# A change to a kernel

A Trainium2 kernel in Tile for eight cores. Each change is traced through the code before it is run; then its result is given, and at the end why.

## The inputs

From the reference program:

~~~python
kernel_name = 'mk_decoder_postln_d1_seqx_r4_4b40fe'
~~~

The reference program's inputs, by name, type and shape, before any split over the cores:

~~~text
x: bfloat16 [4, 1024, 256]
ctx_1024: bfloat16 [4, 64, 256]
L0_attn_Wq: bfloat16 [256, 256]
L0_attn_bq: bfloat16 [256]
L0_attn_Wk: bfloat16 [256, 256]
L0_attn_bk: bfloat16 [256]
L0_attn_Wv: bfloat16 [256, 256]
L0_attn_bv: bfloat16 [256]
L0_attn_Wo: bfloat16 [256, 256]
L0_attn_bo: bfloat16 [256]
L0_xattn_Wq: bfloat16 [256, 256]
L0_xattn_bq: bfloat16 [256]
L0_xattn_Wkv: bfloat16 [512, 256]
L0_xattn_bkv: bfloat16 [512]
L0_xattn_Wo: bfloat16 [256, 256]
L0_xattn_bo: bfloat16 [256]
L0_ffn_ln1_w: bfloat16 [256]
L0_ffn_ln1_b: bfloat16 [256]
L0_ffn_w_qkv: bfloat16 [256, 768]
L0_ffn_w_proj: bfloat16 [256, 256]
L0_ffn_ln2_w: bfloat16 [256]
L0_ffn_ln2_b: bfloat16 [256]
L0_ffn_gate_w: bfloat16 [256, 8]
L0_ffn_gate_b: bfloat16 [8]
L0_ffn_w1: bfloat16 [8, 256, 1024]
L0_ffn_w2: bfloat16 [8, 1024, 256]
~~~

## The kernel

This version passes the check below. Parts that the changes do not touch are left out, as marked.

~~~python
from contextlib import ExitStack
import numpy as np
import ml_dtypes
import concourse.bass as bass
from concourse import mybir
from concourse.libnrt import PhysicalAddress, get_dma_mask_from_physical, logical_to_physical_core_id
F32 = mybir.dt.float32
BF = mybir.dt.bfloat16
I32 = mybir.dt.int32
I16 = mybir.dt.int16
ALU = mybir.AluOpType
ACT = mybir.ActivationFunctionType
AX = mybir.AxisListType
ET = mybir.EngineType
PSUM = bass.MemoryType.PSUM
EPS = 1e-5
MAGIC = 1.5 * 2.0 ** 29
NS = 1024
BLK = 64
NBLK = 15
def input_shard_spec():
    b = (("core_a", "core_b"), None, None)
    return {
        "x": b,
        "ctx_1024": b,
        "L0_attn_Wq": (None, "hbm"),
        "L0_attn_Wk": (None, "hbm"),
        "L0_attn_bq": ("hbm",),
        "L0_attn_bk": ("hbm",),
    }
def dft_tables():
    s = np.arange(512)[:, None].astype(np.float64)
    g = np.arange(256)[None, :].astype(np.float64)
    w = 2 * np.pi / NS
    ev = np.concatenate([np.cos(w * 2 * g * s), np.sin(w * 2 * g * s)], axis=1)
    ev[:, 256] = (-1.0) ** np.arange(512)
    od = np.concatenate([np.cos(w * (2 * g + 1) * s), np.sin(w * (2 * g + 1) * s)], axis=1)
    evi = ev.T * (2.0 / NS)
    evi[0] *= 0.5
    evi[256] *= 0.5
    odi = od.T * (2.0 / NS)
    return [np.ascontiguousarray(t).astype(ml_dtypes.bfloat16) for t in (ev, od, evi, odi)]
def cap(t, off, dims):
    a = t[:]
    return bass.AP(tensor=a.tensor, offset=a.offset + off, ap=[tuple(a.ap[0])] + [tuple(d) for d in dims])
def pair_send(tc, cc, dst, slot, src_of):
    n = None
    for arm in tc.SwitchCoreId([ET.Pool], n=128):
        r = arm.logical % 8
        peer = logical_to_physical_core_id(arm.logical - r + (r ^ 1), arm.node_id_4, trn_type="TRN2")
        mask = get_dma_mask_from_physical(arm.pa.phys, peer)
        pa = PhysicalAddress.from_phys(peer)
        cc.remote_dma(dst, src_of(r), remote_sem=cc.sems[slot], pid=pa.pnc, routing_id=pa.rid, dma_engine_mask=mask)
        k = bin(mask).count("1")
        assert n in (None, k)
        n = k
    return n
def kernel(tc, ins, outs):
    nc = tc.nc
    out = outs[0]
    I = {k.replace("L0_", ""): v for k, v in ins.items()}
    x, ctx = I["x"], I["ctx_1024"]
    GROUP = [list(range(8))]
    PAIRS = [[0, 1], [2, 3], [4, 5], [6, 7]]
    def const(arr, name):
        return nc.inline_tensor(np.ascontiguousarray(arr), name=name)
    tE, tO, tEi, tOi = dft_tables()
# ... lines 68 to 75 left out
    fc = np.concatenate([
        (e8[None, :] <= e8[:, None]).astype(np.float32).reshape(-1),
        (8 - e8).astype(np.float32),
        np.tile(BLK * e8, (8, 1)).astype(np.float32).reshape(-1),
# ... lines 80 to 94 left out
    cst = es.enter_context(tc.tile_pool(name="cst", bufs=1))
    big = es.enter_context(tc.tile_pool(name="big", bufs=1))
    work = es.enter_context(tc.tile_pool(name="work", bufs=2))
    lnp = es.enter_context(tc.tile_pool(name="lnp", bufs=4))
    es1 = ExitStack()
    s1 = es1.enter_context(tc.tile_pool(name="s1", bufs=1))
    XN = s1.tile([128, 8, 256], BF, name="XN")
    nc.sync.dma_start(out=XN[:], in_=x[0].rearrange("(k p) c -> p k c", p=128))
    TE = s1.tile([128, 4, 512], BF, name="TE")
    nc.scalar.dma_start(out=TE[:], in_=cE[:, :].rearrange("(k p) f -> p k f", p=128))
    TO = s1.tile([128, 4, 512], BF, name="TO")
    nc.sync.dma_start(out=TO[:], in_=cO[:, :].rearrange("(k p) f -> p k f", p=128))
    WQK = cst.tile([128, 2, 256], BF, name="WQK")
    nc.scalar.dma_start(out=WQK[:, :, 0:128], in_=I["attn_Wq"][:, :].rearrange("(k p) f -> p k f", p=128))
    nc.scalar.dma_start(out=WQK[:, :, 128:256], in_=I["attn_Wk"][:, :].rearrange("(k p) f -> p k f", p=128))
    bqk = cst.tile([1, 256], BF, name="bqk")
    nc.scalar.dma_start(out=bqk[:, 0:128], in_=I["attn_bq"][None, :])
    nc.scalar.dma_start(out=bqk[:, 128:256], in_=I["attn_bk"][None, :])
    TEI = s1.tile([128, 4, 512], BF, name="TEI")
    nc.sync.dma_start(out=TEI[:], in_=cEi[:, :].rearrange("(k p) f -> p k f", p=128))
    TOI = s1.tile([128, 4, 512], BF, name="TOI")
    nc.sync.dma_start(out=TOI[:], in_=cOi[:, :].rearrange("(k p) f -> p k f", p=128))
    CB = cst.tile([128, 384], BF, name="CB")
    nc.sync.dma_start(out=CB[:], in_=c_bf[:, :])
    ident, Lst, BDm = CB[:, 0:128], CB[:, 128:256], CB[:, 256:384]
    CF = cst.tile([128, 402], F32, name="CF")
# ... lines 121 to 128 left out
    WV = s1.tile([128, 2, 2, 128], BF, name="WV")
    WO = s1.tile([128, 2, 256], BF, name="WO")
    rows = s1.tile([16, 128], BF, name="rows")
# ... lines 132 to 141 left out
    brow = cst.tile([1, 5, 256], BF, name="brow")
# ... lines 143 to 147 left out
    X16 = s1.tile([16, 256], BF, name="X16")
    nc.sync.dma_start(out=X16[:], in_=x[0, 0:16, :])
    CTX = s1.tile([64, 256], BF, name="CTX")
    nc.sync.dma_start(out=CTX[:], in_=ctx[0])
    XW = s1.tile([128, 2, 256], BF, name="XW")
    nc.sync.dma_start(out=XW[:], in_=I["xattn_Wq"][:, :].rearrange("(k p) c -> p k c", p=128))
    XKV = s1.tile([128, 4, 256], BF, name="XKV")
    nc.sync.dma_start(out=XKV[:], in_=I["xattn_Wkv"][:, :].rearrange("(k p) c -> p k c", p=128))
    XO = s1.tile([128, 2, 256], BF, name="XO")
    nc.sync.dma_start(out=XO[:], in_=I["xattn_Wo"][:, :].rearrange("(k p) c -> p k c", p=128))
    XR = cst.tile([128, 4, 256], BF, name="XR")
    for par in range(2):
# ... lines 160 to 163 left out
    WQKV = cst.tile([128, 2, 768], BF, name="WQKV")
    nc.sync.dma_start(out=WQKV[:], in_=I["ffn_w_qkv"][:, :].rearrange("(k p) c -> p k c", p=128))
    WP = cst.tile([128, 2, 256], BF, name="WP")
    nc.sync.dma_start(out=WP[:], in_=I["ffn_w_proj"][:, :].rearrange("(k p) c -> p k c", p=128))
    GW = cst.tile([128, 2, 8], BF, name="GW")
    nc.sync.dma_start(out=GW[:], in_=I["ffn_gate_w"][:, :].rearrange("(k p) c -> p k c", p=128))
    W1 = big.tile([128, 8, 2, 1024], BF, name="W1")
    W2 = big.tile([128, 8, 8, 256], BF, name="W2")
# ... lines 172 to 174 left out
    ones_r = cst.tile([1, 512], BF, name="ones_r")
    nc.vector.memset(ones_r[:], 1.0)
    ones_f = cst.tile([1, 128], F32, name="ones_f")
    nc.vector.memset(ones_f[:], 1.0)
    ones_b = cst.tile([128, 128], BF, name="ones_b")
    nc.gpsimd.memset(ones_b[:], 1.0)
    ones_bf32 = cst.tile([128, 128], F32, name="ones_bf32")
    nc.gpsimd.memset(ones_bf32[:], 1.0)
    dc = cst.tile([1, 128], BF, name="dc")
    nc.vector.memset(dc[:], 0.0)
    nc.vector.memset(dc[:, 0:1], float(NS))
    nhalf = cst.tile([128, 4], F32, name="nhalf")
    nc.gpsimd.memset(nhalf[:], -0.5)
    zero8 = cst.tile([128, 8], F32, name="zero8")
    nc.gpsimd.memset(zero8[:], 0.0)
    neg1 = cst.tile([128, 1], F32, name="neg1")
    nc.gpsimd.memset(neg1[:], -1.0)
    epsc = cst.tile([128, 2], F32, name="epsc")
    nc.gpsimd.memset(epsc[:, 0:1], EPS)
    nc.gpsimd.memset(epsc[:, 1:2], EPS * EPS)
    slot_i = cst.tile([128, NBLK * BLK], I16, name="slot_i")
    nc.gpsimd.iota(slot_i[:], pattern=[[1, NBLK * BLK]], base=0, channel_multiplier=0, allow_small_or_imprecise_dtypes=True)
    o_all = big.tile([128, 8, 4, 256], BF, name="o_all")
    sw_in = cst.tile([128, 512], BF, name="sw_in")
    xn_in = cst.tile([128, 2, 512], BF, name="xn_in")
    warm = cst.tile([128, 512], BF, name="warm")
    nc.vector.memset(warm[:], 0.0)
    U = s1.tile([128, 4, 256], BF, name="U")
    V = s1.tile([128, 4, 256], BF, name="V")
    nc.vector.tensor_tensor(out=U[:], in0=XN[:, 0:4, :], in1=XN[:, 4:8, :], op=ALU.add)
    nc.vector.tensor_tensor(out=V[:], in0=XN[:, 0:4, :], in1=XN[:, 4:8, :], op=ALU.subtract)
    sA = s1.tile([128, 1024], BF, name="sA")
    sB = s1.tile([128, 1024], BF, name="sB")
    with ExitStack() as st:
        p1 = st.enter_context(tc.tile_pool(name="p1", bufs=2, space=PSUM))
        wps = p1.tile([128, 512], F32, name="wps", bufs=1)
        for _ in range(10):
            nc.tensor.matmul(wps[:], lhsT=warm[:, 0:128], rhs=warm[:], start=True, stop=True)
        XF = [s1.tile([128, 2, 512], BF, name=f"XF{t}") for t in range(2)]
        for t, (src, tab) in enumerate(((U, TE), (V, TO))):
            for cc in range(2):
                ps = p1.tile([128, 512], F32, name="psx")
# ... lines 217 to 222 left out
        PF = []
        for t in range(2):
            q = p1.tile([128, 4, 256], F32, name="psq")
# ... lines 226 to 231 left out
            ks = s1.tile([128, 4, 128], F32, name="ks")
            nc.scalar.copy(out=ks[:], in_=q[:, :, 128:256])
            t12 = s1.tile([128, 4, 128], F32, name="t12")
            nc.vector.tensor_tensor(out=t12[:], in0=q[:, :, 0:128], in1=ks[:], op=ALU.mult)
            t3 = s1.tile([128, 2, 128], F32, name="t3")
            nc.vector.tensor_tensor(out=t3[:], in0=q[:, 2:4, 0:128], in1=ks[:, 0:2, :], op=ALU.mult)
            t4 = s1.tile([128, 2, 128], F32, name="t4")
            nc.vector.tensor_tensor(out=t4[:], in0=q[:, 0:2, 0:128], in1=ks[:, 2:4, :], op=ALU.mult)
            pf = work.tile([128, 4, 128], BF, name="pf")
# ... lines 241 to 246 left out
        for t, tab in enumerate((TEI, TOI)):
            ps = p1.tile([128, 512], F32, name="psx")
# ... lines 249 to 251 left out
        babs = s1.tile([128, 512], F32, name="babs")
        nc.scalar.activation(out=babs[:], in_=ab[1][:], func=ACT.Abs)
        hi = s1.tile([128, 512], F32, name="hi")
        nmx = work.tile([128, 1], F32, name="nmx")
        nc.vector.tensor_tensor_reduce(out=hi[:], in0=ab[0][:], in1=babs[:], scale=-1.0, scalar=3.0e38, op0=ALU.add, op1=ALU.min, accum_out=nmx[:])
        lo = s1.tile([128, 512], F32, name="lo")
        nc.vector.tensor_tensor(out=lo[:], in0=ab[0][:], in1=babs[:], op=ALU.subtract)
        sm = work.tile([128, 2], F32, name="sm")
        for q_, (src, sc) in enumerate(((hi, -1.0), (lo, 1.0))):
            nc.scalar.activation(out=cap(sA, 2 * q_, [(4, 256), (1, 2)]), in_=src[:].rearrange("p (a b) -> p a b", b=2), func=ACT.Exp, scale=sc, bias=nmx[:], accum_out=sm[:, q_:q_ + 1])
        rs = cst.tile([128, 1], F32, name="rs")
    cols = cst.tile([128, 16], F32, name="cols")
    Mw = cst.tile([128, 2, 256], BF, name="Mw")
    WqT = cst.tile([128, 2, 256], BF, name="WqT")
    WkvT = cst.tile([128, 2, 512], BF, name="WkvT")
    WoT = cst.tile([128, 2, 256], BF, name="WoT")
    KB = cst.tile([128, 2, 8, 64], BF, name="KB")
    VB = cst.tile([128, 8, 34], BF, name="VB")
    GWf = cst.tile([128, 2, 8], F32, name="GWf")
    gbf = cst.tile([1, 8], F32, name="gbf")
    colb = cst.tile([128, 2], BF, name="colb")
    qkb = cst.tile([128, 4], F32, name="qkb")
    bob = cst.tile([128, 256], F32, name="bob")
    bvp = cst.tile([1, 256], BF, name="bvp")
    GWs = cst.tile([128, 2, 8], F32, name="GWs")
    nc.gpsimd.tensor_copy(out=GWf[:], in_=GW[:])
    nc.gpsimd.tensor_copy(out=gbf[:], in_=brow[:, 3, 0:8])
    gbc = cst.tile([128, 8], F32, name="gbc")
    GH = cst.tile([128, 2, 16], BF, name="GH")
    with ExitStack() as st:
        pp = st.enter_context(tc.tile_pool(name="pp", bufs=1, space=PSUM))
        def tr(dst, src, parts):
            ps = pp.tile([128, 128], BF, name="ptr", bufs=2)
            n_ = src.shape[1]
            nc.tensor.transpose(ps[:n_, :parts], src, ident[:parts, :parts])
            nc.scalar.copy(out=dst, in_=ps[:n_, :parts])
        tr(cols[:, 0:16], rows[:, :], 16)
        nc.scalar.copy(out=colb[:], in_=cols[:, 8:10])
        pgb = pp.tile([128, 512], F32, name="pm", bufs=1)
# ... lines 291 to 297 left out
        gcs = work.tile([128, 8], F32, name="gcs")
        nc.scalar.mul(out=gcs[:], in_=pgb[:, 8:16], mul=1.0 / 256)
        for c in range(2):
            nc.gpsimd.tensor_tensor(out=GWs[:, c, :], in0=GWs[:, c, :], in1=gcs[:], op=ALU.subtract)
            nc.gpsimd.tensor_copy(out=GH[:, c, 0:8], in_=GWs[:, c, :])
            nc.gpsimd.tensor_tensor(out=GH[:, c, 8:16], in0=GWs[:, c, :], in1=GH[:, c, 0:8], op=ALU.subtract)
        nc.gpsimd.tensor_tensor(out=rs[:], in0=sm[:, 0:1], in1=sm[:, 1:2], op=ALU.add)
        nc.gpsimd.tensor_tensor(out=rs[:], in0=rs[:], in1=neg1[:], op=ALU.pow)
        pbo = pp.tile([128, 512], F32, name="pm", bufs=1)
        nc.tensor.matmul(pbo[:, 0:256], lhsT=ones_r[:, 0:128], rhs=brow[:, 2, :], start=True, stop=True)
        nc.scalar.copy(out=bob[:], in_=pbo[:, 0:256])
        xT16 = cst.tile([128, 2, 16], BF, name="xT16")
        for c in range(2):
            tr(xT16[:, c, :], X16[:, c * 128:(c + 1) * 128], 16)
        ctxT = cst.tile([128, 2, 2, 64], BF, name="ctxT")
# ... lines 313 to 320 left out
        for a in range(2):
            ps = pp.tile([128, 512], F32, name="pm", bufs=1)
            for c in range(2):
                nc.tensor.matmul(ps[:, 0:16], lhsT=WV[:, c, a, :], rhs=xT16[:, c, :], start=(c == 0), stop=(c == 1))
            vT = work.tile([128, 16], F32, name="vT")
            nc.scalar.activation(out=vT[:], in_=ps[:, 0:16], func=ACT.Identity, bias=cols[:, 4 + a:5 + a])
            bd = work.tile([128, 8, 16], BF, name="bd")
            nc.gpsimd.tensor_tensor(out=bd[:], in0=BDm.rearrange("p (h i) -> p h i", h=8), in1=vT[:, None, :].to_broadcast([128, 8, 16]), op=ALU.mult)
            ps2 = pp.tile([128, 512], F32, name="pm", bufs=1)
            nc.tensor.matmul(ps2[:, 0:256], lhsT=bd[:].rearrange("p h i -> p (h i)"), rhs=WO[:, a, :], start=True, stop=True)
            if a == 0:
                nc.scalar.mul(out=Mw[:, a, :], in_=ps2[:, 0:256], mul=rs[:, 0:1])
            else:
                nc.scalar.copy(out=Mw[:, a, :], in_=ps2[:, 0:256])
        for f in range(2):
            ps = pp.tile([128, 512], F32, name="pm", bufs=1)
            for c in range(2):
                nc.tensor.matmul(ps[:, 0:64], lhsT=WkvT[:, c, f * 128:(f + 1) * 128], rhs=ctxT[:, c, 0, :], start=(c == 0), stop=(c == 1))
            kT = work.tile([128, 64], BF, name="kT")
            nc.scalar.activation(out=kT[:], in_=ps[:, 0:64], func=ACT.Identity, bias=cols[:, 2 + f:3 + f])
            nc.gpsimd.tensor_scalar(out=kT[:], in0=kT[:], scalar1=0.25, scalar2=1.0, op0=ALU.mult, op1=ALU.mult)
            nc.gpsimd.tensor_tensor(out=KB[:, f], in0=kT[:, None, :].to_broadcast([128, 8, 64]), in1=BDm.rearrange("p (h i) -> p h i", h=8)[:, :, 0:1].to_broadcast([128, 8, 64]), op=ALU.mult)
        ps = pp.tile([128, 512], F32, name="pm", bufs=1)
        for c in range(2):
            nc.tensor.matmul(ps[:, 0:256], lhsT=ctxT[:, c].rearrange("p d k -> p (d k)"), rhs=WkvT[:, c, 256:512], start=(c == 0), stop=False)
        nc.tensor.matmul(ps[:, 0:256], lhsT=ones_r[:, 0:128], rhs=brow[:, 1, :], start=False, stop=True)
        nc.gpsimd.memset(VB[:], 0.0)
        nc.gpsimd.memset(VB[0:64, :, 16:17], 1.0)
# ... lines 349 to 352 left out
        psb = pp.tile([128, 16], F32, name="psb", bufs=1)
# ... lines 354 to 360 left out
        bvc = work.tile([128, 2], BF, name="bvc")
        nc.scalar.copy(out=bvc[:], in_=psb[:, 8:10])
        ps = pp.tile([128, 512], F32, name="pm", bufs=1)
# ... lines 364 to 366 left out
        for c in range(2):
            nc.gpsimd.tensor_scalar(out=WQKV[:, c, :], in0=WQKV[:, c, :], scalar1=cols[:, 6 + c:7 + c], scalar2=1.0, op0=ALU.mult, op1=ALU.mult)
    nc.gpsimd.memset(o_all[:], 0.0)
    cur, nxt = sA, sB
    def stage(o, i0, i1, omax, omin):
        nc.vector.tensor_tensor(out=cap(nxt, *omax), in0=cap(cur, *i0), in1=cap(cur, *i1), op=ALU.max)
        nc.vector.tensor_tensor(out=cap(nxt, *omin), in0=cap(cur, *i0), in1=cap(cur, *i1), op=ALU.min)
    def uniform(base, n, s):
        a = (base, [(2 * s, n // (2 * s)), (1, s)])
        b = (base + s, [(2 * s, n // (2 * s)), (1, s)])
        stage(None, a, b, a, b)
# ... lines 378 to 397 left out
    o0 = nxt[:, bass.ds(h_v * 512, 512)]
    nc.vector.tensor_tensor(out=o0, in0=cap(cur, *a), in1=cap(cur, *b), op=ALU.max)
    o1 = nxt[:, bass.ds(512 - h_v * 512, 512)]
    nc.vector.tensor_tensor(out=o1, in0=cap(cur, *a), in1=cap(cur, *b), op=ALU.min)
    cur, nxt = nxt, cur
    sends = None
    for base in (512, 0):
        c0, n0 = cur, nxt
        a = (base, [(2, 256)])
        b = (base + 1, [(2, 256)])
        nc.vector.tensor_tensor(out=cap(n0, *a), in0=cap(c0, *a), in1=cap(c0, *b), op=ALU.max)
        nc.vector.tensor_tensor(out=cap(n0, *b), in0=cap(c0, *a), in1=cap(c0, *b), op=ALU.min)
        c0, n0 = n0, c0
        for bit in range(7, -1, -1):
# ... lines 412 to 414 left out
            if bit == 0:
                n0 = cst.tile([128, 512], BF, name=f"srt{base}")
                oa = (0, a[1])
                ob = (s, b[1])
            else:
                oa, ob = a, b
            nc.vector.tensor_tensor(out=cap(n0, *oa), in0=cap(c0, *a), in1=cap(c0, *b), op=ALU.max)
            nc.vector.tensor_tensor(out=cap(n0, *ob), in0=cap(c0, *a), in1=cap(c0, *b), op=ALU.min)
            c0, n0 = n0, c0
        if base == 512:
            theirs = cst.tile([128, 512], BF, name="theirs")
            nc.scalar.mul(out=theirs[:], in_=c0[:], mul=rs[:, 0:1])
        else:
            mine = c0
    with tc.collective(replica_groups=GROUP, alternate_barrier_sems=True, shared_outs=[sw_in[:]], sems=1) as cc:
        n = pair_send(tc, cc, sw_in[:], 0, lambda r: theirs[:])
        cc.wait_inc(cc.sems[0], n, acquire=[sw_in[:]])
    es1.close()
    def ln_stats(src, twice=False):
        k = 2 if twice else 1
        b6 = lnp.tile([128, 6], F32, name="b6")
        nc.vector.bn_stats(out=b6[:], in_=src)
        mv = lnp.tile([128, 2], F32, name="mv")
        nc.vector.bn_aggr(out=mv[:], in_=b6[:])
        lnv = lnp.tile([128, 2], F32, name="lnv")
        nc.scalar.activation(out=lnv[:, 0:1], in_=mv[:, 1:2], func=ACT.Ln, bias=epsc[:, 0:1])
        if twice:
            nc.scalar.activation(out=lnv[:, 1:2], in_=mv[:, 1:2], func=ACT.Ln, scale=1.0 + EPS, bias=epsc[:, 1:2])
        rstd = lnp.tile([128, 2], F32, name="rstd")
        nc.scalar.activation(out=rstd[:, 0:k], in_=lnv[:, 0:k], func=ACT.Exp, scale=-0.5)
        return mv, rstd
    def ln_apply_act(dst, src, mv, rstd):
        nmr = lnp.tile([128, 1], F32, name="nmr")
        nc.vector.scalar_tensor_tensor(out=nmr[:], in0=mv[:, 0:1], scalar=-1.0, in1=rstd[:, 0:1], op0=ALU.mult, op1=ALU.mult)
        nc.scalar.activation(out=dst, in_=src, func=ACT.Identity, scale=rstd[:, 0:1], bias=nmr[:])
    def ln_apply(dst, src, mv, rstd, i=0):
        nc.vector.tensor_scalar(out=dst, in0=src, scalar1=mv[:, 0:1], scalar2=rstd[:, i:i + 1], op0=ALU.subtract, op1=ALU.mult)
    x2 = cst.tile([128, 4, 256], F32, name="x2")
    xnT = cst.tile([128, 2, 512], BF, name="xnT")
    es2 = ExitStack()
    s2 = es2.enter_context(tc.tile_pool(name="s2", bufs=1))
    x1 = s2.tile([128, 4, 256], F32, name="x1")
    x1T = s2.tile([128, 2, 512], BF, name="x1T")
    qT = s2.tile([128, 2, 512], BF, name="qT")
    T4 = range(4)
    def rows_of(i):
        return slice(i * 128, (i + 1) * 128)
    with ExitStack() as st:
        p2 = st.enter_context(tc.tile_pool(name="p2", bufs=4, space=PSUM))
        wk = st.enter_context(tc.tile_pool(name="wk", bufs=4))
        def bank(dt=F32):
            return p2.tile([128, 512 if dt == F32 else 1024], dt, name="bk")
        def heat(n, src=None):
            ps = bank()
            for _ in range(n):
                w_ = src.shape[-1]
                nc.tensor.matmul(ps[:, 0:w_], lhsT=warm[:, 0:128], rhs=src[:], start=True, stop=True)
        heat(5, theirs)
        po = [bank() for _ in T4]
        for i in T4:
            o = po[i][:, 0:256]
            nc.tensor.matmul(o, lhsT=ident, rhs=XR[:, i, :], start=True, stop=False)
            nc.tensor.matmul(o, lhsT=ones_r[:, 0:128], rhs=brow[:, 0, :], start=False, stop=False)
        for i in T4:
            nc.tensor.matmul(po[i][:, 0:256], lhsT=sw_in[:, rows_of(i)], rhs=Mw[:, 1, :], start=False, stop=False)
        for i in T4:
            nc.tensor.matmul(po[i][:, 0:256], lhsT=mine[:, rows_of(i)], rhs=Mw[:, 0, :], start=False, stop=True)
        x1b = []
        for i in T4:
            o = po[i][:, 0:256]
            mv, rstd = ln_stats(o)
            t = wk.tile([128, 256], BF, name="x1b")
            ln_apply(t[:], o, mv, rstd)
            x1b.append(t)
            ln_apply_act(x1[:, i, :], o, mv, rstd)
            nc.gpsimd.tensor_tensor(out=x1[:, i, :], in0=x1[:, i, :], in1=bob[:], op=ALU.add)
        for i in T4:
            pt = bank(BF)
            for c in range(2):
                nc.tensor.transpose(pt[:, c * 128:(c + 1) * 128], x1b[i][:, c * 128:(c + 1) * 128], ident)
            nc.scalar.copy(out=x1T[:, :, rows_of(i)], in_=pt[:, 0:256].rearrange("p (c t) -> p c t", c=2))
        for i in T4:
            ps = bank()
            for f in range(2):
                for c in range(2):
                    nc.tensor.matmul(ps[:, f * 128:(f + 1) * 128], lhsT=WqT[:, c, f * 128:(f + 1) * 128], rhs=x1T[:, c, rows_of(i)], start=(c == 0), stop=(c == 1))
            nc.scalar.activation(out=qT[:, 0, rows_of(i)], in_=ps[:, 0:128], func=ACT.Identity, bias=cols[:, 0:1])
            nc.vector.tensor_scalar(out=qT[:, 1, rows_of(i)], in0=ps[:, 128:256], scalar1=cols[:, 1:2], scalar2=None, op0=ALU.add)
        P = []
        for i in T4:
            pn = p2.tile([128, 2, 512], F32, name="pn", bufs=2)
            for f in range(2):
                nc.tensor.matmul(pn[:, f, :], lhsT=qT[:, f, rows_of(i)], rhs=KB[:, f].rearrange("p h k -> p (h k)"), start=True, stop=True)
            nm = wk.tile([128, 16, 1], F32, name="nm")
            sv = pn[:].rearrange("p f (h k) -> p (f h) k", k=64)
            nc.vector.tensor_reduce(out=nm[:], in_=sv, axis=AX.X, op=ALU.max)
            sd = wk.tile([128, 16, 64], F32, name="sd", bufs=2)
            nc.vector.tensor_tensor(out=sd[:], in0=sv, in1=nm[:].to_broadcast([128, 16, 64]), op=ALU.subtract)
            t = wk.tile([128, 1024], BF, name="P")
            nc.scalar.activation(out=t[:], in_=sd[:].rearrange("p h k -> p (h k)"), func=ACT.Exp)
            P.append(t)
        PT = []
        for i in T4:
            pt = bank(BF)
            for j in range(8):
                nc.tensor.transpose(pt[:, j * 128:(j + 1) * 128], P[i][:, j * 128:(j + 1) * 128], ident)
            t = wk.tile([128, 8, 128], BF, name="PT")
            nc.scalar.copy(out=t[:].rearrange("p j t -> p (j t)"), in_=pt[:])
            PT.append(t)
        yb = []
        for i in T4:
            py = bank()
            for j in range(8):
                nc.tensor.matmul(py[:, j * 34:(j + 1) * 34], lhsT=PT[i][:, j, :], rhs=VB[:, j, :], start=True, stop=True)
            pyv = py[:, 0:272].rearrange("p (j a) -> p j a", a=17)
            ri = wk.tile([128, 16, 1], F32, name="ri")
            nc.vector.reciprocal(out=ri[:], in_=pyv[:, :, 16:17])
            t = wk.tile([128, 256], BF, name="yb")
            nc.vector.tensor_tensor(out=t[:].rearrange("p (h d) -> p h d", h=16), in0=pyv[:, :, 0:16], in1=ri[:].to_broadcast([128, 16, 16]), op=ALU.mult)
            yb.append(t)
        yT = []
        for i in T4:
            pt = bank(BF)
            for c in range(2):
                nc.tensor.transpose(pt[:, c * 128:(c + 1) * 128], yb[i][:, c * 128:(c + 1) * 128], ident)
            t = wk.tile([128, 256], BF, name="yT")
            nc.scalar.copy(out=t[:], in_=pt[:, 0:256])
            yT.append(t)
        xh1 = []
        for i in T4:
# ... lines 545 to 548 left out
            z = wk.tile([128, 256], F32, name="z")
            nc.vector.tensor_tensor(out=z[:], in0=o, in1=x1[:, i, :], op=ALU.add)
            mv, rstd = ln_stats(z[:], twice=True)
            t = wk.tile([128, 256], BF, name="xh1")
            ln_apply(t[:], z[:], mv, rstd, 1)
            xh1.append(t)
            nmr = lnp.tile([128, 1], F32, name="nmr2")
            nc.gpsimd.tensor_scalar(out=nmr[:], in0=mv[:, 0:1], scalar1=rstd[:, 0:1], scalar2=-1.0, op0=ALU.mult, op1=ALU.mult)
            nc.gpsimd.tensor_scalar(out=x2[:, i, :], in0=z[:], scalar1=rstd[:, 0:1], scalar2=nmr[:], op0=ALU.mult, op1=ALU.add)
        for i in T4:
            heat(3, yT[3])
            pt = bank(BF)
            for c in range(2):
                nc.tensor.transpose(pt[:, c * 128:(c + 1) * 128], xh1[i][:, c * 128:(c + 1) * 128], ident)
            nc.scalar.copy(out=xnT[:, :, rows_of(i)], in_=pt[:, 0:256].rearrange("p (c t) -> p c t", c=2))
    es2.close()
    with tc.collective(replica_groups=GROUP, alternate_barrier_sems=True, shared_outs=[xn_in[:]], sems=1) as cc:
        n = pair_send(tc, cc, xn_in[:], 0, lambda r: xnT[:])
        cc.wait_inc(cc.sems[0], n, acquire=[xn_in[:]])
    s4 = es.enter_context(tc.tile_pool(name="s4", bufs=1))
    x3 = s4.tile([128, 4, 256], F32, name="x3")
    xh2b = s4.tile([128, 4, 256], BF, name="xh2b")
    of = s4.tile([128, 4, 256], BF, name="of")
    lg = s4.tile([128, 4, 8], F32, name="lg")
    es3 = ExitStack()
    s3 = es3.enter_context(tc.tile_pool(name="s3", bufs=1))
    QT = s3.tile([128, 2, 2, 512], BF, name="QT")
    KT = [s3.tile([128, 2, 512], BF, name=f"KT{s}") for s in range(2)]
    qbm = s3.tile([128, 2, 2], F32, name="qbm")
    for v in range(2):
        nc.gpsimd.tensor_tensor(out=qbm[:, v, :], in0=qkb[:, 0:2], in1=par_mask[:, v:v + 1].to_broadcast([128, 2]), op=ALU.mult)
    VV = [s3.tile([128, 4, 16, 17], BF, name=f"VV{s}") for s in range(2)]
    for s in range(2):
        nc.gpsimd.memset(VV[s][:, :, :, 16:17], 1.0)
    with ExitStack() as st:
        p4 = st.enter_context(tc.tile_pool(name="p4", bufs=1, space=PSUM))
        ptp = st.enter_context(tc.tile_pool(name="ptp", bufs=3))
        wk = st.enter_context(tc.tile_pool(name="wk3", bufs=2))
        def gbank(dt=F32):
            return p4.tile([128, 512 if dt == F32 else 1024], dt, name="gb", bufs=2)
        def q_proj(g, th):
            ps = gbank()
            tok = slice(th * 256, (th + 1) * 256)
            for c in range(2):
                nc.tensor.matmul(ps[:, 0:256], lhsT=WQKV[:, c, g * 128:(g + 1) * 128], rhs=xnT[:, c, tok], start=(c == 0), stop=(c == 1))
            nc.vector.tensor_scalar(out=QT[:, 0, g, tok], in0=ps[:, 0:256], scalar1=qkb[:, g:g + 1], scalar2=par_mask[:, 0:1], op0=ALU.add, op1=ALU.mult)
            if g == 0 and th == 0:
                nc.scalar.activation(out=QT[:, 1, g, tok], in_=ps[:, 0:256], func=ACT.Identity, scale=par_mask[:, 1:2], bias=qbm[:, 1, g:g + 1])
            else:
                nc.vector.tensor_scalar(out=QT[:, 1, g, tok], in0=ps[:, 0:256], scalar1=qkb[:, g:g + 1], scalar2=par_mask[:, 1:2], op0=ALU.add, op1=ALU.mult)
        def k_proj(s, src, g, lo_, n_, eng="dve"):
            ps = gbank()
            tok = slice(lo_, lo_ + n_)
            for c in range(2):
                nc.tensor.matmul(ps[:, 0:n_], lhsT=WQKV[:, c, 256 + g * 128:384 + g * 128], rhs=src[:, c, tok], start=(c == 0), stop=(c == 1))
            if eng == "act":
                nc.scalar.activation(out=KT[s][:, g, tok], in_=ps[:, 0:n_], func=ACT.Identity, bias=qkb[:, 2 + g:3 + g])
            else:
                nc.vector.tensor_scalar(out=KT[s][:, g, tok], in0=ps[:, 0:n_], scalar1=qkb[:, 2 + g:3 + g], scalar2=None, op0=ALU.add)
        def v_proj(s, src, i):
            ps = gbank()
            for c in range(2):
                nc.tensor.matmul(ps[:, 0:256], lhsT=src[:, c, i * 128:(i + 1) * 128], rhs=WQKV[:, c, 512:768], start=(c == 0), stop=(c == 1))
            nc.vector.tensor_copy(out=VV[s][:, i, :, 0:16], in_=ps[:, 0:256].rearrange("p (h d) -> p h d", h=16))
        def post(i, py):
            ri = wk.tile([128, 16, 1], F32, name="ri")
            nc.vector.reciprocal(out=ri[:], in_=py[:, :, 16:17])
            yb = wk.tile([128, 256], BF, name="yb")
            nc.vector.tensor_tensor(out=yb[:].rearrange("p (h d) -> p h d", h=16), in0=py[:, :, 0:16], in1=ri[:].to_broadcast([128, 16, 16]), op=ALU.mult)
            return yb
        G = {"yT": {}, "hl": {}, "rstd": {}}
        def steps(tiles, ybs):
            def flip(i):
                pt = gbank(BF)
                for c in range(2):
                    nc.tensor.transpose(pt[:, c * 128:(c + 1) * 128], ybs[i][:, c * 128:(c + 1) * 128], ident)
                G["yT"][i] = wk.tile([128, 256], BF, name="yT")
                nc.vector.tensor_copy(out=G["yT"][i][:], in_=pt[:, 0:256])
            def proj(i):
                ps = gbank()
                o = ps[:, 0:256]
                nc.tensor.matmul(o, lhsT=ones_r[:, 0:128], rhs=bvp[:], start=True, stop=False)
                for c in range(2):
                    nc.tensor.matmul(o, lhsT=G["yT"][i][:, c * 128:(c + 1) * 128], rhs=WP[:, c, :], start=False, stop=(c == 1))
                nc.vector.tensor_tensor(out=x3[:, i, :], in0=o, in1=x2[:, i, :], op=ALU.add)
                hl = wk.tile([128, 2, 256], BF, name="hl")
                nc.vector.tensor_copy(out=hl[:, 0, :], in_=x3[:, i, :])
                nc.vector.tensor_tensor(out=hl[:, 1, :], in0=x3[:, i, :], in1=hl[:, 0, :], op=ALU.subtract)
                G["hl"][i] = hl
                mv, rstd = ln_stats(x3[:, i, :])
                ln_apply(xh2b[:, i, :], x3[:, i, :], mv, rstd)
                nc.gpsimd.tensor_tensor(out=x3[:, i, :], in0=x3[:, i, :], in1=x2[:, i, :], op=ALU.add)
                G["rstd"][i] = rstd
            def gate(i):
                pt = gbank(BF)
                for t in range(2):
                    for c in range(2):
                        k = 2 * t + c
                        nc.tensor.transpose(pt[:, k * 128:(k + 1) * 128], G["hl"][i][:, t, c * 128:(c + 1) * 128], ident)
                xT = wk.tile([128, 2, 2, 128], BF, name="xT")
                nc.vector.tensor_copy(out=xT[:].rearrange("p t c n -> p (t c n)"), in_=pt[:, 0:512])
                plg = gbank()
                for c in range(2):
                    nc.tensor.matmul(plg[:, 0:16], lhsT=xT[:, 0, c, :], rhs=GH[:, c, :], start=(c == 0), stop=False, skip_group_check=True)
                for c in range(2):
                    nc.tensor.matmul(plg[:, 0:8], lhsT=xT[:, 1, c, :], rhs=GH[:, c, 0:8], start=False, stop=(c == 1), skip_group_check=True)
                la = wk.tile([128, 8], F32, name="la")
                nc.vector.scalar_tensor_tensor(out=la[:], in0=plg[:, 8:16], scalar=G["rstd"][i][:, 0:1], in1=gbc[:], op0=ALU.mult, op1=ALU.add)
                nc.vector.scalar_tensor_tensor(out=lg[:, i, :], in0=plg[:, 0:8], scalar=G["rstd"][i][:, 0:1], in1=la[:], op0=ALU.mult, op1=ALU.add)
            return [(lambda f=f, i=i: f(i)) for f in (flip, proj, gate) for i in tiles]
        units = [(qh, s, hp, kp) for qh in range(2) for s in range(2) for kp in range(2) for hp in range(8)]
        def heads_of(hp):
            return [8 * (hp // 4) + 2 * (2 * (hp % 2) + a) + (hp // 2) % 2 for a in range(2)]
        pys = {}
        sc = {}
        def scores(u):
            qh, s, hp, kp = units[u]
            g, par = hp // 4, (hp // 2) % 2
            ps = p4.tile([128, 2, 2, 256], F32, name="psc", bufs=2)
            for kk in range(2):
                kc = 2 * kp + kk
                for a in range(2):
                    r0 = 64 * (hp % 2) + 32 * a
                    nc.tensor.matmul(ps[:, a, kk, :], lhsT=KT[s][r0:r0 + 32, g, kc * 128:(kc + 1) * 128], rhs=QT[r0:r0 + 32, par, g, qh * 256:(qh + 1) * 256], start=True, stop=True)
            sc[u] = ps
        q_proj(0, 0)
        k_proj(0, xnT, 0, 0, 256, "act")
        scores(0)
        scores(1)
        v_proj(0, xnT, 0)
        v_proj(0, xnT, 1)
        q_proj(1, 0)
        k_proj(0, xnT, 1, 0, 256)
        k_proj(0, xnT, 0, 256, 256)
        k_proj(0, xnT, 1, 256, 256)
        v_proj(0, xnT, 2)
        v_proj(0, xnT, 3)
        later = [lambda: k_proj(1, xn_in, 0, 0, 512), lambda: k_proj(1, xn_in, 1, 0, 512)]
        later += [lambda i=i: v_proj(1, xn_in, i) for i in range(4)]
        later += [lambda g=g: q_proj(g, 1) for g in range(2)]
        ybs = {}
        early = []
        for u, (qh, s, hp, kp) in enumerate(units):
            if s == 0 and hp == 0 and kp == 0:
                for t in range(2):
                    pys[2 * qh + t] = p4.tile([128, 16, 17], F32, name=f"py{t}")
            pt = ptp.tile([128, 2, 2, 256], BF, name="pt4")
            nc.scalar.activation(out=pt[:], in_=sc.pop(u)[:], func=ACT.Exp, scale=0.25)
            if u + 2 < len(units):
                scores(u + 2)
            for a in range(2):
                hd = heads_of(hp)[a]
                for kk in range(2):
                    kc = 2 * kp + kk
                    for t in range(2):
                        nc.tensor.matmul(pys[2 * qh + t][:, hd, :], lhsT=pt[:, a, kk, t * 128:(t + 1) * 128], rhs=VV[s][:, kc, hd, :], start=(u % 32 == 0 and a == 0 and kk == 0), stop=(u % 32 == 31 and a == 1 and kk == 1), skip_group_check=True)
            if u >= 6 and later:
                later.pop(0)()
            if u in (31, 63):
                for t in range(2):
                    ybs[2 * qh + t] = post(2 * qh + t, pys[2 * qh + t])
            if u >= 34 and early:
                early.pop(0)()
            if u == 31:
                early = steps([0, 1], ybs)
        for f_ in steps([2, 3], ybs):
            f_()
        rstd = G["rstd"][3]
        dum = lnp.tile([128, 1], F32, name="dum")
        nc.scalar.activation(out=dum[:], in_=rstd[:, 0:1], func=ACT.Gelu_apprx_tanh)
    es3.close()
    PM = s4.tile([128, 4, NBLK * BLK], BF, name="PM")
    PMT = s4.tile([128, 8, 512], BF, name="PMT")
    xs = s4.tile([128, 2, NBLK * BLK], BF, name="xs")
    with ExitStack() as st:
        p5 = st.enter_context(tc.tile_pool(name="p5", bufs=1, space=PSUM))
        mx = work.tile([128, 4, 1], F32, name="mx")
        nc.vector.tensor_reduce(out=mx[:], in_=lg[:], axis=AX.X, op=ALU.max)
        key = work.tile([128, 4, 8], F32, name="key")
        nc.vector.tensor_tensor(out=key[:], in0=lg[:], in1=mx[:].to_broadcast([128, 4, 8]), op=ALU.is_ge)
        nc.vector.tensor_tensor(out=key[:], in0=key[:], in1=rev8[:, None, :].to_broadcast([128, 4, 8]), op=ALU.mult)
        nc.vector.tensor_reduce(out=mx[:], in_=key[:], axis=AX.X, op=ALU.max)
        oh = work.tile([128, 4, 8], BF, name="oh")
        nc.vector.tensor_tensor(out=oh[:], in0=key[:], in1=mx[:].to_broadcast([128, 4, 8]), op=ALU.is_equal)
        prk = p5.tile([128, 5, 8], F32, name="prk", bufs=1)
        for j in range(4):
            nc.tensor.matmul(prk[:, 4, :], lhsT=ones_b[:], rhs=oh[:, j, :], start=(j == 0), stop=(j == 3))
        for i in range(4):
            for j in range(i):
                nc.tensor.matmul(prk[:, i, :], lhsT=ones_b[:], rhs=oh[:, j, :], start=(j == 0), stop=False)
            nc.tensor.matmul(prk[:, i, :], lhsT=Lst, rhs=oh[:, i, :], start=(i == 0), stop=True)
        nb = work.tile([128, 8], F32, name="nb")
        nc.vector.tensor_scalar(out=nb[:], in0=prk[:, 4, :], scalar1=31.5, scalar2=MAGIC, op0=ALU.add, op1=ALU.add)
        nc.vector.tensor_scalar(out=nb[:], in0=nb[:], scalar1=MAGIC, scalar2=None, op0=ALU.subtract)
        end = work.tile([128, 8], F32, name="end")
        nc.vector.tensor_tensor_scan(out=end[:], data0=nb[:], data1=zero8[:], initial=0.0, op0=ALU.add, op1=ALU.add)
        bas = work.tile([128, 8], F32, name="bas")
        nc.vector.tensor_tensor(out=bas[:], in0=end[:], in1=nb[:], op=ALU.subtract)
        pin = work.tile([128, 512], BF, name="pin")
        nc.scalar.activation(out=pin[:], in_=xh2b[:, 0:2, :].rearrange("p i c -> p (i c)"), func=ACT.Identity, bias=nb[:, 0:1])
        hps = p5.tile([128, 512], F32, name="hps", bufs=1)
        for _ in range(6):
            nc.tensor.matmul(hps[:], lhsT=warm[:, 0:128], rhs=pin[:], start=True, stop=True)
        rk = work.tile([128, 4, 8], F32, name="rk")
        nc.vector.tensor_tensor(out=rk[:], in0=prk[:, 0:4, :], in1=bas[:, None, :].to_broadcast([128, 4, 8]), op=ALU.add)
        nc.vector.tensor_tensor(out=rk[:], in0=rk[:], in1=oh[:], op=ALU.mult)
        pos = work.tile([128, 4], F32, name="pos")
        nc.vector.tensor_reduce(out=pos[:], in_=rk[:], axis=AX.X, op=ALU.add)
        ecmp = work.tile([1, 16, 8], F32, name="ecmp")
        nc.vector.tensor_tensor(out=ecmp[:], in0=blk[0:1], in1=end[0:1, None, :].to_broadcast([1, 16, 8]), op=ALU.is_ge)
        eb = work.tile([1, 16], F32, name="eb")
        nc.vector.tensor_reduce(out=eb[:], in_=ecmp[:], axis=AX.X, op=ALU.add)
        ebi = work.tile([1, 16], I32, name="ebi")
        nc.vector.tensor_scalar(out=ebi[:], in0=eb[:], scalar1=7.0, scalar2=2048.0, op0=ALU.min, op1=ALU.mult)
        for i in range(4):
            nc.vector.tensor_scalar(out=PM[:, i, :], in0=slot_i[:], scalar1=pos[:, i:i + 1], scalar2=None, op0=ALU.is_equal)
        ppos = p5.tile([128, 512], F32, name="ppos", bufs=1)
        for i in range(4):
            dg = work.tile([128, 128], F32, name="dg")
            nc.scalar.mul(out=dg[:], in_=identf, mul=pos[:, i:i + 1])
            nc.tensor.matmul(ppos[:, i * 128:(i + 1) * 128], lhsT=ones_bf32[:], rhs=dg[:], start=True, stop=True)
        posr = work.tile([128, 512], I16, name="posr")
        nc.scalar.copy(out=posr[:], in_=ppos[:])
    with ExitStack() as st:
        p6 = st.enter_context(tc.tile_pool(name="p6", bufs=1, space=PSUM))
        wb = st.enter_context(tc.tile_pool(name="wb", bufs=4))
# ... lines 775 to 777 left out
        def copies(b):
            rv = nc.values_load(ebi[0:1, b:b + 1], engines=(ET.DVE, ET.Activation), min_val=0, max_val=7 * 2048, skip_runtime_bounds_check_because="clamped to the last expert")
            w1b = wb.tile([128, 2, 1024], BF, name="w1b")
            (nc.scalar.copy if b == 0 else nc.vector.tensor_copy)(out=w1b[:].rearrange("p k h -> p (k h)"), in_=W1f[:, bass.ds(rv, 2048)])
            w2b = wb.tile([128, 8, 256], BF, name="w2b")
            if b % 3 == 2:
                nc.scalar.copy(out=w2b[:].rearrange("p k h -> p (k h)"), in_=W2f[:, bass.ds(rv, 2048)])
            else:
                nc.vector.tensor_copy(out=w2b[:].rearrange("p k h -> p (k h)"), in_=W2f[:, bass.ds(rv, 2048)])
            wts[b] = (w1b, w2b)
        hTs = {}
        def first(b):
            w1b = wts[b][0]
            ph = p6.tile([128, 8, 64], F32, name="ph", bufs=2)
            for hc in range(8):
                for c in range(2):
                    nc.tensor.matmul(ph[:, hc, :], lhsT=w1b[:, c, hc * 128:(hc + 1) * 128], rhs=xs[:, c, b * 64:(b + 1) * 64], start=(c == 0), stop=(c == 1))
            hT = wb.tile([128, 8, 64], BF, name="hT")
            nc.scalar.activation(out=hT[:], in_=ph[:], func=ACT.Gelu_apprx_tanh)
            hTs[b] = hT
        copies(0)
        for lo_, hi_ in ((0, 256), (256, 512), (512, 960)):
            for c in range(2):
                ps = p6.tile([128, 512], F32, name="pg", bufs=2)
                for i in range(4):
                    nc.tensor.matmul(ps[:, 0:hi_ - lo_], lhsT=xh2b[:, i, c * 128:(c + 1) * 128], rhs=PM[:, i, lo_:hi_], start=(i == 0), stop=(i == 3))
                nc.scalar.activation(out=xs[:, c, lo_:hi_], in_=ps[:, 0:hi_ - lo_], func=ACT.Identity, scale=cols[:, 10 + c:11 + c], bias=cols[:, 12 + c:13 + c])
            if lo_ == 0:
                copies(1)
        for k in range(8):
            nc.vector.tensor_scalar(out=PMT[:, k, :], in0=posr[:], scalar1=slotid[:, k:k + 1], scalar2=None, op0=ALU.is_equal)
        pmo = [p6.tile([128, 2, 256], F32, name=f"pmo{j}", bufs=1) for j in range(2)]
# ... lines 810 to 812 left out
        for q in range(npair):
# ... lines 814 to 821 left out
            pyb = p6.tile([128, 256], F32, name="pyb", bufs=2)
            for hc in range(8):
                for b in blks:
                    r0 = 64 * (b % 2)
                    nc.tensor.matmul(pyb[r0:r0 + 64, :], lhsT=hTs[b][:, hc, :], rhs=wts[b][1][:, hc, :], start=(hc == 0), stop=(hc == 7))
            n_ = 64 * len(blks)
            yb = wb.tile([128, 256], BF, name="ybm")
            nc.vector.tensor_copy(out=yb[:n_], in_=pyb[:n_])
            for i in range(4):
                nc.tensor.matmul(pmo[i // 2][:, i % 2, :], lhsT=PMT[:n_, q, i * 128:(i + 1) * 128], rhs=yb[:n_], start=(q == 0 and i % 2 == 0), stop=False, skip_group_check=True)
        for q in range(2):
            mv = lnp.tile([128, 2, 2], F32, name="mvf")
            for k in range(2):
                i = 2 * q + k
                nc.vector.tensor_tensor(out=x3[:, i, :], in0=pmo[q][:, k, :], in1=x3[:, i, :], op=ALU.add)
                b6 = lnp.tile([128, 6], F32, name="b6")
                nc.vector.bn_stats(out=b6[:], in_=x3[:, i, :])
                nc.vector.bn_aggr(out=mv[:, k, :], in_=b6[:])
            rstd = lnp.tile([128, 2], F32, name="rstd")
            nc.gpsimd.tensor_scalar(out=rstd[:], in0=mv[:, :, 1], scalar1=EPS, scalar2=1.0, op0=ALU.add, op1=ALU.mult)
            nc.gpsimd.tensor_tensor(out=rstd[:], in0=rstd[:], in1=nhalf[:, 0:2], op=ALU.pow)
            for k in range(2):
                i = 2 * q + k
                nc.vector.tensor_scalar(out=of[:, i, :], in0=x3[:, i, :], scalar1=mv[:, k, 0:1], scalar2=rstd[:, k:k + 1], op0=ALU.subtract, op1=ALU.mult)
                nc.scalar.copy(out=o_all[:, 0, i, :], in_=of[:, i, :])
    with tc.collective(replica_groups=GROUP, alternate_barrier_sems=True, shared_outs=[o_all[:]], sems=4) as cc:
        total = 0
        for arm in tc.SwitchCoreId([ET.Pool], n=128):
            r = arm.logical % 8
            dst = logical_to_physical_core_id(arm.logical - r, arm.node_id_4, trn_type="TRN2")
            if r:
                mask = get_dma_mask_from_physical(arm.pa.phys, dst)
                pa = PhysicalAddress.from_phys(dst)
                for i in range(4):
                    cc.remote_dma(o_all[:, r, i, :], of[:, i, :], remote_sem=cc.sems[i], pid=pa.pnc, routing_id=pa.rid, dma_engine_mask=mask)
            else:
                cc.wait_entry_barrier(synchronizes=[o_all[:, 1:8]])
                cnt = 0
                for q in range(1, 8):
                    src = logical_to_physical_core_id(arm.logical + q, arm.node_id_4, trn_type="TRN2")
                    cnt += bin(get_dma_mask_from_physical(src, dst)).count("1")
                for i in range(4):
                    cc.wait_inc(cc.sems[i], cnt, acquire=[o_all[:, 1:8, i, :]])
    for i in range(4):
        for par in range(2):
            o = out[:, :, :].rearrange("b (h q i j) c -> i q j (b h) c", h=2, q=2, i=4)
            (nc.sync if par else nc.scalar).dma_start(out=o[i, par], in_=o_all[par::2, :, i, :])
    es.close()
~~~

## The check

Each version is built for the chip and then run in the instruction-level simulator with its race detector on. The run must end, and the outputs must be finite and agree with the reference within bounds. A version can fail by a data race, a semaphore race, a deadlock, NaN or inf, wrong values, a read of memory that it has not written, or a refusal by the build. The simulator fills memory that was never written with NaN and refuses most reads of bytes that still belong to an earlier tile. Tile gives a tile its slot at its first write; tiles of one tag take their slots in the order in which the code first writes them, while other ready work may be reordered; a deadlock over slots is found when the kernel is built. The race detector takes semaphore waits and drains, with what follows from them, as order. Queue order serves between TensorE's matmuls and transposes, except in the row-tile case below; on another engine it does not order a compute instruction's write after an earlier compute instruction's read, whatever the distance. It also counts as data races, when nothing orders them, two engines on one PSUM bank and 32-partition quadrant, reads included; two matmuls from different row tiles of one tiling mode into one bank and quadrant; and two Pool instructions in which different Q7 cores both read or both write the same 16 partitions, the cores being counted from each operand's start partition. A wait on an engine's compute instruction covers its earlier compute instructions. Most reads of SBUF or PSUM bytes last written under another tensor's name are refused, padding included.

## Change 1, to the kernel above

~~~diff
--- before.py
+++ after.py
@@ -656,6 +656,44 @@
                 nc.vector.scalar_tensor_tensor(out=la[:], in0=plg[:, 8:16], scalar=G["rstd"][i][:, 0:1], in1=gbc[:], op0=ALU.mult, op1=ALU.add)
                 nc.vector.scalar_tensor_tensor(out=lg[:, i, :], in0=plg[:, 0:8], scalar=G["rstd"][i][:, 0:1], in1=la[:], op0=ALU.mult, op1=ALU.add)
             return [(lambda f=f, i=i: f(i)) for f in (flip, proj, gate) for i in tiles]
+        flag = wk.tile([1, 1], I32, name="flag", bufs=1)
+        qkm = wk.tile([128, 4, 2], F32, name="qkm", bufs=1)
+        over = wk.tile([128, 2], BF, name="over", bufs=1)
+        bnd = wk.tile([128, 2], BF, name="bnd", bufs=1)
+        def bound_parts():
+            nc.vector.tensor_reduce(out=qkm[:, 0, :], in_=QT[:].rearrange("p v g t -> p g v t"), axis=AX.XY, op=ALU.max, apply_absolute_value=True)
+            for s in range(2):
+                nc.vector.tensor_reduce(out=qkm[:, 1 + s, :], in_=KT[s][:], axis=AX.X, op=ALU.max, apply_absolute_value=True)
+        def bound_heads():
+            nc.vector.tensor_tensor(out=qkm[:, 3, :], in0=qkm[:, 1, :], in1=qkm[:, 2, :], op=ALU.max)
+            nc.vector.tensor_tensor(out=bnd[:], in0=qkm[:, 3, :], in1=qkm[:, 0, :], op=ALU.mult)
+            ps = gbank()
+            nc.tensor.matmul(ps[:, 0:2], lhsT=BDm, rhs=bnd[:], start=True, stop=True)
+            nc.vector.tensor_scalar(out=over[:], in0=ps[:, 0:2], scalar1=236.0, scalar2=None, op0=ALU.is_gt)
+        def bound_flag():
+            ps = gbank()
+            nc.tensor.matmul(ps[0:1, 0:2], lhsT=ones_b[:, 0:1], rhs=over[:], start=True, stop=True)
+            cnt = wk.tile([1, 1], F32, name="cnt", bufs=1)
+            nc.vector.tensor_reduce(out=cnt[:], in_=ps[0:1, 0:2], axis=AX.X, op=ALU.add)
+            nc.vector.tensor_copy(out=flag[:], in_=cnt[:])
+        def exact(i, py):
+            for hd in range(16):
+                g, par, r0 = hd // 8, hd % 2, 32 * ((hd % 8) // 2)
+                ps = p4.tile([128, 2, 512], F32, name="psc", bufs=2)
+                for s in range(2):
+                    nc.tensor.matmul(ps[:, s, :], lhsT=QT[r0:r0 + 32, par, g, i * 128:(i + 1) * 128], rhs=KT[s][r0:r0 + 32, g, :], start=True, stop=True)
+                nm = wk.tile([128, 1], F32, name="nmf")
+                nc.vector.tensor_reduce(out=nm[:], in_=ps[:], axis=AX.XY, op=ALU.max, negate=True)
+                nc.vector.tensor_scalar(out=nm[:], in0=nm[:], scalar1=0.25, scalar2=None, op0=ALU.mult)
+                pf_ = ptp.tile([128, 2, 512], BF, name="pt4")
+                nc.scalar.activation(out=pf_[:], in_=ps[:], func=ACT.Exp, scale=0.25, bias=nm[:])
+                pt = gbank(BF)
+                for k in range(8):
+                    nc.tensor.transpose(pt[:, k * 128:(k + 1) * 128], pf_[:, k // 4, (k % 4) * 128:(k % 4 + 1) * 128], ident)
+                pT = ptp.tile([128, 8, 128], BF, name="pt4")
+                nc.vector.tensor_copy(out=pT[:].rearrange("p k t -> p (k t)"), in_=pt[:])
+                for k in range(8):
+                    nc.tensor.matmul(py[:, hd, :], lhsT=pT[:, k, :], rhs=VV[k // 4][:, k % 4, hd, :], start=(hd == 0 and k == 0), stop=(hd == 15 and k == 7), skip_group_check=True)
         units = [(qh, s, hp, kp) for qh in range(2) for s in range(2) for kp in range(2) for hp in range(8)]
         def heads_of(hp):
             return [8 * (hp // 4) + 2 * (2 * (hp % 2) + a) + (hp // 2) % 2 for a in range(2)]
@@ -686,6 +724,7 @@
         later = [lambda: k_proj(1, xn_in, 0, 0, 512), lambda: k_proj(1, xn_in, 1, 0, 512)]
         later += [lambda i=i: v_proj(1, xn_in, i) for i in range(4)]
         later += [lambda g=g: q_proj(g, 1) for g in range(2)]
+        later += [bound_parts, bound_heads, bound_flag]
         ybs = {}
         early = []
         for u, (qh, s, hp, kp) in enumerate(units):
@@ -714,6 +753,15 @@
         for f_ in steps([2, 3], ybs):
             f_()
         rstd = G["rstd"][3]
+        unsafe = nc.values_load(flag[0:1, 0:1], engines=(ET.PE, ET.DVE, ET.Activation, ET.Pool), min_val=0, max_val=256, skip_runtime_bounds_check_because="a count of heads")
+        with tc.If(unsafe > 0):
+            for qh in range(2):
+                for t in range(2):
+                    py = p4.tile([128, 16, 17], F32, name=f"py{t}")
+                    exact(2 * qh + t, py)
+                    ybs[2 * qh + t] = post(2 * qh + t, py)
+                for f_ in steps([2 * qh, 2 * qh + 1], ybs):
+                    f_()
         dum = lnp.tile([128, 1], F32, name="dum")
         nc.scalar.activation(out=dum[:], in_=rstd[:, 0:1], func=ACT.Gelu_apprx_tanh)
     es3.close()
~~~

### Trace

1. Hunks in the diff's order.
 - Hunk 1 adds SBUF tiles in `wk`: `flag` [1,1] I32, `qkm` [128,4,2] F32, `over` and `bnd` [128,2] BF, all `bufs=1`. It defines `bound_parts`, `bound_heads` and `bound_flag` (tag `gb`, plus `cnt`) and `exact` (tags `psc`, `gb`, `pt4`, `nmf`, target `py`).
 - Hunk 2 appends the three bound functions to `later`.
 - Hunk 3 loads `flag` into registers on PE, DVE, Activation and Pool. It adds `tc.If(unsafe > 0)`, which redoes all four tiles through `exact`, `post` and `steps`, reusing tags `py0`, `py1`, `yb`, `ri`, `yT`, `hl`, `xT`, `la` and the `lnp` tags.

2. When do the bound functions run? `if u >= 6 and later: later.pop(0)()` pops one item per trip. Two `k_proj`, four `v_proj` and two `q_proj` take u=6 to 13. Then `bound_parts` is at u=14, `bound_heads` at 15 and `bound_flag` at 16. All eleven are popped long before u=63, so `flag` is always written before `values_load`.

3. Are all bytes that `bound_parts` reads written? QT is [128,2,2,512]. `q_proj(0,0)` and `q_proj(1,0)` write tokens 0 to 255 for both v, and the popped `q_proj(g,1)` write 256 to 511 at u=12 and 13. KT[0] is filled by four calls (both g, both halves), and KT[1] by two calls of 512 at u=6 and 7. So there is no unwritten byte. Rearranged QT is p,g,v,t; reducing XY leaves [128,2], matching `qkm[:, 0, :]`. KT reduced over X leaves [128,2], matching rows 1 and 2. Row 3 is written before `bnd` reads it.

4. Is `bound_heads` legal? `lhsT=BDm` is [128,128] BF and `rhs=bnd` is [128,2] BF, so the output is [128,2] in one `gb` bank. K is 128, so there is no row tiling. `over` reads one PSUM tensor and writes SBUF. In `bound_flag`, `ones_b[:, 0:1]` by `over` gives [1,2]. The reduction reads exactly `ps[0:1, 0:2]` into F32 `cnt`, which is copied to I32. Each column is at most 128, so the sum is at most 256, the declared `max_val`. Pool touches no PSUM here.

5. Does `gb` order stay sound? Tag `gb` has two slots. Each new tile has one matmul and one DVE reader and then becomes free; no tile is held while another is awaited. `over` and `bnd` have one writer and one reader each. This closes on `ps = gbank()` being local to each function.

6. PSUM total in `p4`: `psc` is 2 x 4096 B, four banks; `gb` is two banks; `py0` and `py1` are one each (272 x 4 = 1088 B). That makes eight. The new `psc` tile [128,2,512] F32 is also 4096 B, the new `gb` BF tile is 2048 B, and `py` keeps its shape. There is no growth. In SBUF the `pt4` tiles are 2048 B as before ([2,512] and [8,128] BF), and the rest is a few hundred bytes of padded small tiles.

7. Does `exact` address the same heads as the main path? The main path uses `heads_of`: head = 8g + 2(2(hp%2)+a) + par, with r0 = 64(hp%2)+32a. In `exact`, for hd=0: g 0, par 0, r0 0. For hd=7: g 0, par 1, r0 96. For hd=15: g 1, par 1, r0 96. For hd 7, 2(hp%2)+a = 3, so r0 = 96 in both paths. The zeroed parity half in QT selects the head within the 32 rows.

8. Row tiles: heads 0 and 1 use r0=0, and heads 2 and 3 use r0=32. Can two row tiles meet in one bank? `ps[:, s, :]` fills one whole bank per s, and both s of a head share one row tile. Head 2 reuses head 0's `psc` slot only after head 0's reduce and Exp have read it, since release depends on all accessors. The matmuls into that bank are therefore separated by a wait.

9. Softmax and accumulation: the reduce gives -max over 2 x 512, the scale is 0.25, and Exp uses scale 0.25 with that bias, so exponents are at most 0. The transpose of `pf_[:, k // 4, (k % 4)*128...]` gives keys by tokens, matched with `VV[k // 4][:, k % 4, hd, :]`. At hd=0, k=0, `start` clears the `py` bank's bits. Each later head's k=0 finds its columns clear and overwrites, and k=1 to 7 add. The Trainium skill's PSUM page gives this idiom: `first_mm` only on the first matmul in the bank, with disjoint columns for later groups. Head columns hd*17 are disjoint, and the transposes go to `gb` banks.

10. `pt4` has three slots. The order is pf_0, pT_0, pf_1, pT_1 and so on. pf_ frees after eight transposes and pT after eight matmuls, and neither waits on a later tile of that tag. `nmf` has two slots with in-place scaling; the Exp read frees it.

11. Could the slots deadlock through `rstd = G["rstd"][3]`, captured before the If and read by `dum` after it? In `lnp`, tag `rstd` has four slots, and tiles 0, 1, 2 and 3 take theirs before the If. Tiles 0 to 2 end in `gate`, before the If; tile 3 is also read by `dum`, which is written after the If but does not depend on it. Inside, `steps([0,1])` takes two slots and its gates free them before `steps([2,3])` asks for two more. Slots come from a free pool, and ready work may be reordered, so `dum` can read tile 3 ahead of the If and free its slot. The `rstd` writing lines in `ln_stats` are printed. Other tags have no reader beyond the If.

12. Which tile does `dum` read if the branch is skipped? It reads the captured old tile, written unconditionally. Were `G["rstd"][3]` read after the If, it would be a tile never written on a skipped branch; the capture precedes `with tc.If`.

13. Is the redo repeatable when taken? `proj` writes x3 afresh from `o` and x2, then adds x2 once on Pool; it does not add onto the earlier x3. `xh2b` and `lg` are fully overwritten. x2, WP, bvp and GH are only read. So both branches end in complete x3, xh2b and lg, and a skipped branch leaves the first results.

14. Engines in the If: matmul on PE, reduces and copies on DVE, Exp and Ln on Activation, the x3 add on Pool. All four hold the register, and SP has no instruction inside. Later readers of lg, xh2b and x3 rely on Tile's semaphores around the conditional. The Trainium skill does not say how those are generated, and no line here adds hand-made waits or remote traffic inside it.

15. Pool neighbours: the x3 adds cover all 128 partitions from start 0, so each Q7 core keeps its own 16. Each x3 add follows DVE writers through tracked dependencies.

16. Weighing: no certain fault is found. The bound threshold 236 x 0.25 = 59 keeps exp finite in F32 and BF on the fast path, and the exact path is stable. The riskiest new access is the reading of `rstd` after the If while four more `rstd` tiles are taken inside it. It is closed by `rstd = G["rstd"][3]` standing before the If, so that `dum` waits for nothing inside it. The remaining doubt lies in the build of a large conditional, with a slot deadlock as the next candidate. The forecast is a pass.

Verdict before the run: it passes the check (chance of passing: 73 in 100).

### Result

The version passed the check.

## Why change 1 passed

A near version read memory that it had not written, or went out of bounds:

~~~text
concourse.bass_interp.WorkerFailure: Worker process crashed during simulation: 1 (exit code 1), 2 (exit code 1), 3 (exit code 1), 4 (exit code 1), 5 (exit code 1), 6 (exit code 1), 7 (exit code 1), 8 (exit code 1)
Worker 1 raised RuntimeError: Attempt to read data for sbuf tensor rstd_4439 (id: 526) accessed memory that's potentially conflicting with
- rstd_2532 (line 443, id: 294)
(The other workers' errors are in this exception's `raised`, and on stderr.)
~~~

From that version to this one:

~~~diff
--- before.py
+++ after.py
@@ -753,4 +753,5 @@
         for f_ in steps([2, 3], ybs):
             f_()
+        rstd = G["rstd"][3]
         unsafe = nc.values_load(flag[0:1, 0:1], engines=(ET.PE, ET.DVE, ET.Activation, ET.Pool), min_val=0, max_val=256, skip_runtime_bounds_check_because="a count of heads")
         with tc.If(unsafe > 0):
@@ -762,5 +763,4 @@
                 for f_ in steps([2 * qh, 2 * qh + 1], ybs):
                     f_()
-        rstd = G["rstd"][3]
         dum = lnp.tile([128, 1], F32, name="dum")
         nc.scalar.activation(out=dum[:], in_=rstd[:, 0:1], func=ACT.Gelu_apprx_tanh)
~~~

The place most likely to break was the dummy Gelu activation after the conditional, which reads `rstd[:, 0:1]`. Inside `tc.If(unsafe > 0)`, `steps` calls `proj`, and `G["rstd"][i] = rstd` rebinds the dictionary while the code is traced, whether or not the branch is taken at run time.

In the near version `rstd = G["rstd"][3]` stood after the conditional, so `dum` named the tile allocated inside it. With the branch skipped, that tile's Exp never executes and its slot keeps bytes written under an earlier tile's name. The message shows this pairing: a read of `rstd_4439` met bytes of `rstd_2532`. Likely `rstd_4439` is the conditional's tile 3 and `rstd_2532` an earlier tile in the same slot; the message does not name the reading instruction.

The moved line binds the tile that `steps([2, 3], ybs)` wrote unconditionally just before. The deciding rule, from the check's text and the message, is that most reads of bytes last written under another tensor's name are refused. The other results redone in the branch (`x3`, `xh2b`, `lg`) live in fixed tiles written before it too. `flag` is written at u=16 by `bound_flag`, long before its load.

On a chip. No chip run of this version is shown, and a pass in the simulator leaves that open.

The trace in hindsight. Steps 12 and 13 decided it: the captured tile is written on every path, and the redone results have complete values either way.

Step 11 holds: the captured tile's last reader, `dum`, does not depend on the conditional and can be scheduled ahead of it. Slots come from a free pool, so the captured tile's slot can pass on once its readers, `dum` included, have finished. Step 5 is too broad at "Each new tile has one matmul": that fits `bound_heads` and `bound_flag`, while `pt = gbank(BF)` in `exact` takes eight transposes. That tile still has one DVE reader, so the step's conclusion stands. The build's success settles the slot deadlock doubt, and this run settles the read after the conditional. That the branch itself computes right values is not run as far as the result shows; steps 7 to 9 rest on reading alone. Step 14's semaphores around the conditional were left to Tile, a guess the pass supports.

To carry over. When a conditional's body re-runs Python helpers that rebind a dictionary of tiles, check that every read after the conditional uses a tile written on the skipped path as well.
